# Expert FFN tile loop: weight splitting, tile transposes and prefetch DMAs rescheduled within each tile's work

A Trainium2 kernel in raw Bass, reviewed for correctness before it was run.

## The reference

~~~python
import numpy as np
import jax
import jax.numpy as jnp
def _softmax(x, axis=-1):
    return jax.nn.softmax(x, axis=axis)
def _gelu(x):
    return jax.nn.gelu(x, approximate=True)
def _silu(x):
    return jax.nn.silu(x)
def _sigmoid(x):
    return jax.nn.sigmoid(x)
def _layernorm(x, axis=-1, eps=1e-05):
    m = jnp.mean(x, axis=axis, keepdims=True)
    v = jnp.var(x, axis=axis, keepdims=True)
    return (x - m) / jnp.sqrt(v + eps)
def _scatter_add(tgt, idx, src, axis=0):
    return tgt.at[idx].add(src)
def _segment_sum(src, seg, n):
    return jax.ops.segment_sum(src, seg, n)
kernel_name = 'mk_xattn_ffn_d1_seqx_r4_7b0150'
def setup_inputs(seed: int=0):
    np.random.seed(seed)
    _w = jnp.asarray
    def _rec_inputs():
        import jax
        import jax.numpy as jnp
        _rk = jax.random.key(seed)
        x = 7.22e-05 + 1 * jax.random.normal(jax.random.fold_in(_rk, 1), (8, 256, 256), jnp.float32)
        _lenS = 256 - jax.random.randint(jax.random.fold_in(_rk, 7), (8,), 0, max(1, 256 // 4) + 1, jnp.int32)
        _lenS2 = 256 - jax.random.randint(jax.random.fold_in(_rk, 8), (8,), 0, max(1, 256 // 4) + 1, jnp.int32)
        _ctx_1024P = jax.random.normal(jax.random.fold_in(_rk, 11), (8, 16, 256), jnp.float32)
        _ctx_1024c = jax.random.dirichlet(jax.random.fold_in(_rk, 511), 0.3 * jnp.ones((16,), jnp.float32), (8, 256))
        _ctx_1024t = jnp.einsum('bsk,bkd->bsd', _ctx_1024c, _ctx_1024P)
        _ctx_1024t = _ctx_1024t * jax.lax.rsqrt(jnp.mean(jnp.square(_ctx_1024t)) + 1e-12) * 0.953939
        ctx_1024 = 4.13588e-05 + 0.999923 * (_ctx_1024t + 0.3 * jax.random.normal(jax.random.fold_in(_rk, 611), (8, 256, 256), jnp.float32))
        _validS = jnp.arange(256)[None, :] < _lenS[:, None]
        _validS2 = jnp.arange(256)[None, :] < _lenS2[:, None]
        _causal = jnp.tril(jnp.ones((256, 256), dtype=bool))
        mask_BxS2_bf1 = jnp.ones((8, 256), dtype=bool)
        mask_BxSxS2_bf1 = jnp.ones((8, 256, 256), dtype=bool)
        return (x, ctx_1024, mask_BxS2_bf1, mask_BxSxS2_bf1)
    x, ctx_1024, mask_BxS2_bf1, mask_BxSxS2_bf1 = _rec_inputs()
    def _L0_xattn_setup():
        import jax, jax.numpy as jnp
        import numpy as np
        N, L, E, H = (4, 512, 256, 16)
        D = E // H
        key = jax.random.key(seed)
        ks = jax.random.split(key, 8)
        s = 1.0 / np.sqrt(E)
        return {'Q': jax.random.normal(ks[0], (N, L, E), jnp.float32), 'K': jax.random.normal(ks[1], (N, L, E), jnp.float32), 'V': jax.random.normal(ks[2], (N, L, E), jnp.float32), 'Wq': jax.random.normal(ks[3], (E, E), jnp.float32) * s, 'Wk': jax.random.normal(ks[4], (E, E), jnp.float32) * s, 'Wv': jax.random.normal(ks[5], (E, E), jnp.float32) * s, 'Wo': jax.random.normal(ks[6], (E, E), jnp.float32) * s, 'bo': jax.random.normal(ks[7], (E,), jnp.float32) * s, 'padding_mask': jnp.ones((N, L), dtype=bool), 'attention_mask': jnp.ones((N, L, L), dtype=bool)}
    _L0_xattn_all = _L0_xattn_setup()
    _L0_xattn_in = {k: v for k, v in _L0_xattn_all.items() if k in ('Wq', 'Wk', 'Wv', 'Wo', 'bo')}
    del _L0_xattn_all
    def _L0_ffn_setup():
        import jax, jax.numpy as jnp
        import numpy as np
        D_MODEL = 256
        N_EXPERTS = 8
        TOP_K = 2
        FFN_HIDDEN = 4 * D_MODEL
        key = jax.random.key(seed)
        ks = jax.random.split(key, 6)
        def xavier(k, shape):
            fan_in, fan_out = (shape[-2], shape[-1])
            lim = jnp.sqrt(6.0 / (fan_in + fan_out))
            return jax.random.uniform(k, shape, jnp.float32, -lim, lim)
        x = jax.random.normal(ks[0], (4, 512, D_MODEL), jnp.float32)
        w_gate = xavier(ks[1], (N_EXPERTS, D_MODEL))
        W1 = xavier(ks[2], (N_EXPERTS, D_MODEL, FFN_HIDDEN))
        b1 = jnp.zeros((N_EXPERTS, FFN_HIDDEN), jnp.float32)
        W2 = xavier(ks[3], (N_EXPERTS, FFN_HIDDEN, D_MODEL))
        b2 = jnp.zeros((N_EXPERTS, D_MODEL), jnp.float32)
        return {'x': x, 'w_gate': w_gate, 'W1': W1, 'b1': b1, 'W2': W2, 'b2': b2}
    _L0_ffn_all = _L0_ffn_setup()
    _L0_ffn_in = {k: v for k, v in _L0_ffn_all.items() if k in ('w_gate', 'W1', 'b1', 'W2', 'b2')}
    del _L0_ffn_all
    return {'x': x, 'ctx_1024': ctx_1024, 'mask_BxS2_bf1': mask_BxS2_bf1, 'mask_BxSxS2_bf1': mask_BxSxS2_bf1, 'L0_xattn_Wq': _L0_xattn_in['Wq'], 'L0_xattn_Wk': _L0_xattn_in['Wk'], 'L0_xattn_Wv': _L0_xattn_in['Wv'], 'L0_xattn_Wo': _L0_xattn_in['Wo'], 'L0_xattn_bo': _L0_xattn_in['bo'], 'L0_ffn_w_gate': _L0_ffn_in['w_gate'], 'L0_ffn_W1': _L0_ffn_in['W1'], 'L0_ffn_b1': _L0_ffn_in['b1'], 'L0_ffn_W2': _L0_ffn_in['W2'], 'L0_ffn_b2': _L0_ffn_in['b2']}
def reference(x, ctx_1024, mask_BxS2_bf1, mask_BxSxS2_bf1, L0_xattn_Wq, L0_xattn_Wk, L0_xattn_Wv, L0_xattn_Wo, L0_xattn_bo, L0_ffn_w_gate, L0_ffn_W1, L0_ffn_b1, L0_ffn_W2, L0_ffn_b2):
    import jax
    import jax.numpy as jnp
    def _L0_xattn_ref(Q, K, V, Wq, Wk, Wv, Wo, bo, padding_mask, attention_mask):
        import jax, jax.numpy as jnp
        import numpy as np
        N, L, E, H = (4, 512, 256, 16)
        D = E // H
        n, lq, e = Q.shape
        q = jnp.einsum('nle,fe->nlf', Q, Wq).reshape(n, lq, H, D).transpose(0, 2, 1, 3)
        k = jnp.einsum('nle,fe->nlf', K, Wk).reshape(n, -1, H, D).transpose(0, 2, 1, 3)
        v = jnp.einsum('nle,fe->nlf', V, Wv).reshape(n, -1, H, D).transpose(0, 2, 1, 3)
        attn = jnp.einsum('nhqd,nhkd->nhqk', q, k) / jnp.sqrt(jnp.asarray(D, q.dtype))
        neg_inf = jnp.asarray(-jnp.inf, attn.dtype)
        attn = jnp.where(padding_mask[:, None, :, None], attn, neg_inf)
        attn = jnp.where(attention_mask[:, None], attn, neg_inf)
        p = jax.nn.softmax(attn, axis=-1)
        out = jnp.einsum('nhqk,nhkd->nhqd', p, v)
        out = out.transpose(0, 2, 1, 3).reshape(n, lq, e)
        return jnp.einsum('nle,fe->nlf', out, Wo) + bo
    def _L0_ffn_ref(x, w_gate, W1, b1, W2, b2):
        import jax, jax.numpy as jnp
        import numpy as np
        D_MODEL = 256
        N_EXPERTS = 8
        TOP_K = 2
        FFN_HIDDEN = 4 * D_MODEL
        B, S, D = x.shape
        flat_x = x.reshape(-1, D)
        gate = jax.nn.softmax(flat_x @ w_gate.T, axis=-1)
        topk_scores, topk_idx = jax.lax.top_k(gate, TOP_K)
        cw = (jax.nn.one_hot(topk_idx, N_EXPERTS, dtype=flat_x.dtype) * topk_scores[..., None]).sum(axis=1)
        h = jax.nn.gelu(jnp.einsum('td,edh->teh', flat_x, W1) + b1, approximate=False)
        y = jnp.einsum('teh,ehd->ted', h, W2) + b2
        out = jnp.einsum('ted,te->td', y, cw)
        return out.reshape(B, S, D)
    x = x + _L0_xattn_ref(_layernorm(x, axis=-1), ctx_1024, ctx_1024, L0_xattn_Wq, L0_xattn_Wk, L0_xattn_Wv, L0_xattn_Wo, L0_xattn_bo, mask_BxS2_bf1, mask_BxSxS2_bf1)
    x = x + _L0_ffn_ref(_layernorm(x, axis=-1), L0_ffn_w_gate, L0_ffn_W1, L0_ffn_b1, L0_ffn_W2, L0_ffn_b2)
    return x
_drawn_inputs = setup_inputs
def setup_inputs(seed=0):
    import zlib
    import numpy as np
    out = dict(_drawn_inputs(seed))
    spreads = {'L0_ffn_b1': (0.0, 0.1), 'L0_ffn_b2': (0.0, 0.1)}
    factors = {}
    for name, (base, spread) in spreads.items():
        noise = np.random.default_rng([zlib.crc32(name.encode()), seed]).standard_normal(out[name].shape)
        drawn = base * np.exp(spread * noise) if base else spread * noise
        out[name] = jnp.asarray(drawn.astype(out[name].dtype))
    for name, factor in factors.items():
        out[name] = (out[name] * factor).astype(out[name].dtype)
    return out
~~~

## The kernel before

This version passed the check below.

Parts that the change does not touch are left out, as marked.

~~~python
from contextlib import ExitStack
import numpy as np
import concourse.bass as bass
from concourse import mybir
F32 = mybir.dt.float32
F32R = mybir.dt.float32r
BF16 = mybir.dt.bfloat16
U8 = mybir.dt.uint8
I32 = mybir.dt.int32
I16 = mybir.dt.int16
ALU = mybir.AluOpType
ACT = mybir.ActivationFunctionType
AX = mybir.AxisListType
P = 128
LN_EPS = 1e-5
BIG = 2.0 ** 100
FAR = 2.0 ** 17
class Step:
    def __init__(self, ctx, nc, name, by=1):
        self.sem, self.by, self.count, self.waited = ctx.enter_context(nc.semaphore(name)), by, 0, {}
    def did(self, instruction):
        instruction.then_inc(self.sem, self.by)
        self.count += self.by
def need(engine, step, count=None):
    count = step.count if count is None else count
    if count > step.waited.get(engine, 0):
        engine.wait_ge(step.sem, count)
# ... lines 28 to 57 left out
def build(nc, x, ctxT, pad, pad_c_in, mask, maskT, WqT_in, WkT_in, WvT_in, WoT_in, bo, wgT_in, W1, b1T_in, W2, b2, out):
    pe, dve, act, pool, sp = nc.tensor, nc.vector, nc.scalar, nc.gpsimd, nc.sync
    NB, L, E = x.shape
    NE, _, F = W1.shape
    D = 16
    H = E // D
    TT = L // P
    KC = E // P
    NT = NB * TT
    HALF = 4 * D
    MQ = H * HALF // P
    MF = F // P
    OQ = 4
    OS = P // OQ
    SCALE = 1.0 / float(np.sqrt(D))
    TS = 256
    TOP = 2
    REGION = NT * P + TS
    EXTRA = (TOP * NT * P - NE) // TS
    NTILE = NE + EXTRA
    MORE = NT * P // TS - 1
    assert TT == 2 and KC == 2 and H == 16 and MQ == 8
    x_d = x.rearrange("n (t p) e -> n p t e", p=P)
    c_d = ctxT.rearrange("n (k p) l -> n p k l", p=P)
# ... lines 82 to 84 left out
    lists = nc.dram_tensor("lists", [NE * REGION, E], F32, kind="Internal").ap()
    results = nc.dram_tensor("results", [NTILE * TS, E], F32, kind="Internal").ap()
    top = ExitStack()
    with top:
        def step(name, by=1):
            return Step(top, nc, name, by)
        def sb(ctx, name, shape, dt=F32):
            return ctx.enter_context(nc.sbuf_tensor(name, shape, dt))
# ... lines 93 to 105 left out
        A = ExitStack()
        bank = [A.enter_context(nc.psum_tensor(f"bank{i}", [P, 512], F32)) for i in range(8)]
        s1_bank, s2_bank, pv_bank = bank[0:2], bank[2:4], bank[4]
        MISC = (5, 6, 7)
# ... lines 110 to 135 left out
        Q = [sb(A, f"Q{i}", [P, MQ, L], F32R) for i in range(3)]
        K = [sb(A, f"K{i}", [P, MQ, L], F32R) for i in range(3)]
        V = [sb(A, f"V{i}", [P, TT, H, OS]) for i in range(3)]
# ... lines 139 to 289 left out
        OT = [[sb(A, f"OT{i}{q}", [P, L]) for q in range(H // OQ)] for i in range(2)]
# ... lines 291 to 312 left out
        def turn_rows(source, src, tag, dst):
# ... lines 314 to 327 left out
            if len(dst) == 2:
                parts(v, dst[0][:], dst[1][:])
            else:
                act_misc.did(act.activation(dst[0][:], v, ACT.Copy))
            give(b)
# ... lines 333 to 345 left out
        def product(o, lhs, rhs):
# ... lines 347 to 349 left out
            return i
        def norm(n, which, src, dst, last_read):
            need(dve, pool_ln)
            for t in range(TT):
                dve_ln.did(dve.bn_stats(stats[which][:, t], src[:, t]))
            yield
            need(dve, dve_ln)
            for t in range(TT):
                dve_ln.did(dve.bn_aggr(mv[which][:, t], stats[which][:, t]))
            need(pool, dve_ln)
            pool_ln.did(pool.tensor_scalar(ve[which][:], mv[which][:, :, 1], LN_EPS, None, ALU.add))
            need(pool, pool_ln)
            pool_ln.did(pool.tensor_tensor(rstd[which][:], ve[which][:], half[:], ALU.pow))
            here = pool_ln.count
            yield
# ... lines 365 to 367 left out
            for t in range(TT):
                dve_ln.did(dve.tensor_scalar(dst[:, t], src[:, t], mv[which][:, t, 0:1], rstd[which][:, t:t + 1],
                                             ALU.subtract, ALU.mult))
            here = ((dve_ln, dve_ln.count),)
            yield
            made[("xn", "x2n")[which], n] = here
        def norm1(n):
            need(dve, ld_x[n % 2])
# ... lines 376 to 380 left out
        def masks(n):
# ... lines 382 to 404 left out
            dve_misc.did(dve.tensor_tensor(nanb[:, n * TT:(n + 1) * TT], free_[:], free_[:], ALU.subtract))
        def project(n, which, w, src):
            tag = (("x", "c")[which], n)
            while tag not in made:
                yield
# ... lines 410 to 419 left out
            need(dve, pe_misc, here)
            parts(bank[b][:].rearrange("p (k l) -> p k l", k=KC), flat[which][0][:], flat[which][1][:])
            give(b)
            here = ((act_misc, act_misc.count), (dve_misc, dve_misc.count))
            yield
            made[("q", "k")[which], n] = here
        def heads_rows(n, which, pick, m0, dst):
            tag = (("q", "k")[which], n)
            while tag not in made:
                yield
            b = yield from claim()
            yield from wait_made(tag)
            for m in range(m0, m0 + 2):
                chunk, s = divmod(2 * m, P // D)
                for part in range(2):
                    i = pe.matmul(bank[b][:, (m - m0) * L:(m - m0 + 1) * L], pick[part][:, s:s + 2].rearrange(
                        "p s c d -> p (s c d)"), flat[which][part][:, chunk, :], start=(part == 0), stop=(part == 1))
            pe_misc.did(i)
            here = pe_misc.count
# ... lines 439 to 592 left out
        def route(n):
# ... lines 594 to 640 left out
            T = slice(n * TT, (n + 1) * TT)
# ... lines 642 to 718 left out
        NG = NB * H
        going = []
        for g in range(min(starts), max(starts) + 2 * H):
# ... lines 722 to 731 left out
            if 0 <= g - LAG2 < NG:
                exponentials(g - LAG2)
            if 0 <= g - LAGV < NG and (g - LAGV) % OQ == OQ - 1:
                copy_out(g - LAGV)
            going = [p for p in going if next(p, "end") != "end"]
            for piece in starts.get(g, []):
                p = piece()
                if next(p, "end") != "end":
                    going.append(p)
        assert not going
        with nc.tensor.If(hidden_keys):
            pe.write(masked=True)
        with nc.tensor.Else():
            pe.write(masked=False)
        pe = nc.tensor
        A.close()
        for engine in (sp, act, dve, pe, pool):
            for stage in (act_bq, dve_bk, dve_lo, pe_misc, dve_misc, act_misc, pe_pv, pe_s2, act_exp, dve_ln, dve_gate, dve_ot, pool_ln,
                          pool_x2):
                need(engine, stage)
        w1_in.append(sb(top, "w1_in1", [P, KC, F]))
        w2_in.append(sb(top, "w2_in1", [P, MF, E]))
        W1p = [[sb(top, f"W1p{i}{q}", [P, KC, F], F32R) for q in range(2)] for i in range(2)]
        W2p = [[sb(top, f"W2p{i}{q}", [P, MF, E], F32R) for q in range(2)] for i in range(2)]
        b2_in = [sb(top, f"b2_in{i}", [P, E]) for i in range(3)]
        b1c = [sb(top, f"b1c{i}", [P, MF]) for i in range(2)]
        xg = [sb(top, f"xg{i}", [P, TS // P, E]) for i in range(2)]
        xgT = [[sb(top, f"xgT{i}{q}", [P, KC, TS], F32R) for q in range(2)] for i in range(2)]
        hf = [sb(top, f"hf{i}", [P, 2, TS]) for i in range(2)]
        hp = [[sb(top, f"hp{i}{q}", [P, MF, TS], F32R) for q in range(2)] for i in range(2)]
        y = [sb(top, f"y{i}", [P, TS // P, E]) for i in range(2)]
        x_bank = [top.enter_context(nc.psum_tensor("x_bank", [P, 512], F32))]
        h_bank = [top.enter_context(nc.psum_tensor(f"h_bank{i}", [P, 2, TS], F32)) for i in range(4)]
        y_bank = [top.enter_context(nc.psum_tensor(f"y_bank{i}", [P, TS // P, E], F32)) for i in range(2)]
        n_bank = top.enter_context(nc.psum_tensor("n_bank", [P, NE], F32))
        count = sb(top, "count", [P, NE])
        steps = sb(top, "steps", [P, NE, MORE])
        extra = sb(top, "extra", [P, NE])
        prod = sb(top, "prod", [P, NE, NE])
        pre = sb(top, "pre", [P, NE])
        upto = sb(top, "upto", [P, NE])
        last = sb(top, "last", [P, 1])
        number = sb(top, "number", [P, EXTRA])
        over_ = sb(top, "over_", [P, EXTRA, NE])
        past = sb(top, "past", [P, EXTRA, NE])
        tile_e = sb(top, "tile_e", [P, EXTRA])
        tile_s = sb(top, "tile_s", [P, EXTRA])
        table = sb(top, "table", [P, 2, EXTRA], I32)
        zrow = sb(top, "zrow", [P, NE], I32)
        place_ = sb(top, "place_", [P, NT, NE])
        beyond = sb(top, "beyond", [P, NT, NE])
        shift = sb(top, "shift", [P, 2, NE])
        low = sb(top, "low", [P, NT])
        is_k = sb(top, "is_k", [P, 2, NT, NE])
        picked = sb(top, "picked", [P, NT, NE])
        found = sb(top, "found", [P, 2, NT])
        gates = sb(top, "gates", [P, 2, NT])
        index = sb(top, "index", [P, 2, NT], I32)
        dve_r, pool_r, pe_r = step("dve_r"), step("pool_r"), step("pe_r")
        ld_xg = [step(f"ld_xg{i}", 16) for i in range(2)]
        ld_b2 = [step(f"ld_b2{i}", 16) for i in range(3)]
        act_w, dve_w1, dve_w2 = step("act_w"), step("dve_w1"), step("dve_w2")
        pe_xg, act_xg, dve_xg = step("pe_xg"), step("act_xg"), step("dve_xg")
        pe_h, act_h, dve_h = step("pe_h"), step("act_h"), step("dve_h")
        pe_y, dve_y = step("pe_y"), step("dve_y")
        dve_b1, act_b1, act_hi = step("dve_b1"), step("act_b1"), step("act_hi")
        st_y = step("st_y", 16)
        ld_r = [step(f"ld_r{i}", 16) for i in range(4)]
        dve_o = step("dve_o")
        st_out = step("st_out", 16)
        for k in range(MORE):
            pool_r.did(pool.memset(steps[:, :, k:k + 1], float(TS * (k + 1))))
        for k in range(EXTRA):
            pool_r.did(pool.memset(number[:, k:k + 1], float(k)))
        def tables():
            def row(v, shape):
                return v.rearrange("p (o e) -> p o e", o=1).to_broadcast(shape)
            def col(v, shape):
                return v.rearrange("p (e o) -> p e o", o=1).to_broadcast(shape)
            pe_r.did(pe.matmul(n_bank[:], onesb[:], run[:], start=True, stop=True))
            need(dve, pe_r)
            need(dve, pool_r)
            dve_r.did(dve.tensor_copy(count[:], n_bank[:]))
            yield
            need(dve, dve_r)
            dve_r.did(dve.tensor_tensor(zrow[:], count[:], base[:], ALU.add))
            yield
            need(dve, dve_r)
            dve_r.did(dve.tensor_tensor(steps[:], col(count[:], [P, NE, MORE]), steps[:], ALU.is_gt))
            yield
            need(dve, dve_r)
            dve_r.did(dve.tensor_reduce(extra[:], steps[:], AX.X, ALU.add))
            yield
            need(dve, dve_r)
            dve_r.did(dve.tensor_tensor(prod[:], row(extra[:], [P, NE, NE]), less[:], ALU.mult))
            yield
            need(dve, dve_r)
            dve_r.did(dve.tensor_reduce(pre[:], prod[:], AX.X, ALU.add))
            yield
            need(dve, dve_r)
            dve_r.did(dve.tensor_tensor(upto[:], pre[:], extra[:], ALU.add))
            yield
            need(dve, dve_r)
            dve_r.did(dve.tensor_scalar(last[:], upto[:, NE - 1:NE], -1.0, None, ALU.add))
            yield
            need(dve, dve_r)
            dve_r.did(dve.tensor_scalar(number[:], number[:], last[:], None, ALU.min))
            yield
            need(dve, dve_r)
            full = [P, EXTRA, NE]
            dve_r.did(dve.tensor_tensor(over_[:], row(upto[:], full), col(number[:], full), ALU.is_le))
            yield
            need(dve, dve_r)
            dve_r.did(dve.tensor_reduce(tile_e[:], over_[:], AX.X, ALU.add))
            yield
            need(dve, dve_r)
            dve_r.did(dve.tensor_tensor(past[:], over_[:], row(extra[:], full), ALU.mult))
            yield
            need(dve, dve_r)
            dve_r.did(dve.tensor_reduce(tile_s[:], past[:], AX.X, ALU.add))
            yield
            need(dve, dve_r)
            dve_r.did(dve.tensor_tensor(tile_s[:], number[:], tile_s[:], ALU.subtract))
            yield
            need(dve, dve_r)
            dve_r.did(dve.tensor_scalar(tile_s[:], tile_s[:], 1.0, float(TS), ALU.add, ALU.mult))
            yield
            need(dve, dve_r)
            dve_r.did(dve.scalar_tensor_tensor(table[:, 0], tile_e[:], float(REGION), tile_s[:], ALU.mult, ALU.add))
            yield
            need(dve, dve_r)
            dve_r.did(dve.tensor_copy(table[:, 1], tile_e[:]))
            yield
            need(dve, dve_r)
            table_done.append(dve_r.count)
            bt = base[:].rearrange("p (o e) -> p o e", o=1).to_broadcast([P, NT, NE])
            dve_r.did(dve.tensor_tensor(place_[:], place[:], bt, ALU.subtract))
            yield
            need(dve, dve_r)
            dve_r.did(dve.tensor_scalar(shift[:, 0], base[:], TS / REGION, None, ALU.mult))
            yield
            need(dve, dve_r)
            dve_r.did(dve.tensor_scalar(shift[:, 1], pre[:], float(TS), float((NE - 1) * TS), ALU.mult, ALU.add))
            yield
            need(dve, dve_r)
            dve_r.did(dve.tensor_tensor(shift[:, 1], shift[:, 1], shift[:, 0], ALU.subtract))
            yield
            need(dve, dve_r)
            dve_r.did(dve.tensor_scalar(beyond[:], place_[:], float(TS), None, ALU.is_ge))
            yield
            need(dve, dve_r)
            wide = [P, NT, NE]
            dve_r.did(dve.tensor_tensor(beyond[:], beyond[:], row(shift[:, 1], wide), ALU.mult))
            yield
            need(dve, dve_r)
            dve_r.did(dve.tensor_tensor(place_[:], place_[:], row(shift[:, 0], wide), ALU.add))
            yield
            need(dve, dve_r)
            dve_r.did(dve.tensor_tensor(place_[:], place_[:], beyond[:], ALU.add))
            yield
            need(dve, dve_r)
            dve_r.did(dve.scalar_tensor_tensor(beyond[:], chosen[:], -FAR, place[:], ALU.mult, ALU.add))
            yield
            need(dve, dve_r)
            dve_r.did(dve.tensor_reduce(low[:], beyond[:], AX.X, ALU.min))
            yield
            need(dve, dve_r)
            dve_r.did(dve.tensor_tensor(is_k[:, 0], beyond[:], col(low[:], wide), ALU.is_equal))
            yield
            need(dve, dve_r)
            dve_r.did(dve.tensor_tensor(is_k[:, 1], chosen[:], is_k[:, 0], ALU.subtract))
            yield
            need(dve, dve_r)
            for k in range(TOP):
                dve_r.did(dve.tensor_tensor(picked[:], is_k[:, k], place_[:], ALU.mult))
                yield
                need(dve, dve_r)
                dve_r.did(dve.tensor_reduce(found[:, k], picked[:], AX.X, ALU.add))
                yield
                need(dve, dve_r)
                dve_r.did(dve.tensor_copy(index[:, k], found[:, k]))
                yield
                need(dve, dve_r)
                dve_r.did(dve.tensor_tensor(picked[:], is_k[:, k], weight[:], ALU.mult))
                yield
                need(dve, dve_r)
                dve_r.did(dve.tensor_reduce(gates[:, k], picked[:], AX.X, ALU.add))
                yield
                need(dve, dve_r)
        W1_d = W1.rearrange("e (k p) f -> e p k f", p=P)
        W2_d = W2.rearrange("e (m p) d -> e p m d", p=P)
        b2_d = b2.rearrange("(o e) d -> o e d", o=1)
        where = {}
        def load_weights(i):
            k = i % 2
            if i < NE:
                w1, w2, bb = W1_d[i], W2_d[i], b2_d[:, i, :]
            else:
                e = where[i][1]
                w1, w2 = (w[bass.ds(e, 1)].rearrange("o p a b -> (o p) a b") for w in (W1_d, W2_d))
                bb = b2_d[:, bass.ds(e, 1), :].rearrange("o u d -> o (u d)")
            if i > 1:
                need(sp, dve_w1)
            ld_w1[k].did(sp.dma_start(w1_in[k][:], w1))
            if i > 1:
                need(sp, dve_w2)
            ld_w2[k].did(sp.dma_start(w2_in[k][:], w2))
            need(sp, dve_y)
            ld_b2[i % 3].did(sp.dma_start(b2_in[i % 3][:], bb.to_broadcast([P, E])))
        def load_rows(i):
            k = i % 2
            if i >= NE:
                need(sp, dve_r, table_done[0])
                where[i] = (sp.value_load(table[0:1, 0, i - NE:i - NE + 1], min_val=0, max_val=NE * REGION - TS),
                            sp.value_load(table[0:1, 1, i - NE:i - NE + 1], min_val=0, max_val=NE - 1))
            if i == 0:
                need(sp, st_list[0])
                need(sp, st_list[1])
                need(sp, st_zero)
                ld_b2[0].did(sp.dma_start(b2_in[0][:], b2_d[:, 0, :].to_broadcast([P, E])))
            if i == NE:
                need(sp, ld_xg[0])
                need(sp, ld_xg[1])
                for e in range(NE):
                    z = sp.value_load(zrow[0:1, e:e + 1], min_val=e * REGION, max_val=e * REGION + REGION - TS)
                    st_zero.did(sp.dma_start(lists[bass.ds(z, TS), :].rearrange("(t p) e -> p t e", p=P), zero[:]))
                need(sp, st_zero)
            rows_ = lists[i * REGION:i * REGION + TS, :] if i < NE else lists[bass.ds(where[i][0], TS), :]
            need(sp, pe_xg)
            ld_xg[k].did(sp.dma_start(xg[k][:], rows_.rearrange("(t p) e -> p t e", p=P)))
        def split(i, which, part):
            src, dst, ld, stage, reader = ((w1_in, W1p, ld_w1, dve_w1, pe_h), (w2_in, W2p, ld_w2, dve_w2, pe_y))[which]
            k = i % 2
            n = src[k].shape[1] // 2
            c = slice(part * n, (part + 1) * n)
            need(act, ld[k])
            need(act, reader)
            act_w.did(act.activation(dst[k][0][:, c], src[k][:, c], ACT.Copy))
            yield
            need(dve, ld[k])
            need(dve, reader)
            need(dve, act_w)
            stage.did(dve.tensor_tensor(dst[k][1][:, c], src[k][:, c], dst[k][0][:, c].bitcast(F32), ALU.subtract))
        def turn_tile(i):
            k = i % 2
            need(pe, ld_xg[k])
            need(pe, dve_xg)
            for kc in range(KC):
                for t in range(TS // P):
                    ins = pe.transpose(x_bank[0][:, kc * TS + t * P:kc * TS + (t + 1) * P],
                                       xg[k][:, t, kc * P:(kc + 1) * P], ident[:])
            pe_xg.did(ins)
            need(act, pe_xg)
            need(act, pe_h)
            v = x_bank[0][:].rearrange("p (k l) -> p k l", k=KC)
            act_xg.did(act.activation(xgT[k][0][:], v, ACT.Copy))
            need(dve, act_xg)
            dve_xg.did(dve.tensor_tensor(xgT[k][1][:], v, xgT[k][0][:].bitcast(F32), ALU.subtract))
        def bias1(i):
            if i < NE:
                return b1T[:, i * MF:(i + 1) * MF]
            e = dve.value_load(table[0:1, 1, i - NE:i - NE + 1], min_val=0, max_val=NE - 1)
            need(dve, act_h)
            need(dve, act_b1)
            dve_b1.did(dve.tensor_copy(b1c[i % 2][:], b1T[:, bass.ds(e * MF, MF)]))
            return b1c[i % 2][:]
        def hidden(i, pair):
            k = i % 2
            b = h_bank[pair]
            need(pe, act_h, max(act_h.count - 6, 0))
            if pair == 0:
                need(pe, dve_w1)
                need(pe, dve_xg)
            for u in range(2):
                m = 2 * pair + u
                terms = [(kc, a, c) for kc in range(KC) for a, c in ((0, 0), (0, 1), (1, 0))]
                for j, (kc, a, c) in enumerate(terms):
                    ins = pe.matmul(b[:, u, :], W1p[k][a][:, kc, m * P:(m + 1) * P], xgT[k][c][:, kc, :],
                                    start=(j == 0), stop=(j == len(terms) - 1))
            pe_h.did(ins)
        def gelu(i, pair, bias):
            need(act, pe_h, i * (MF // 2) + pair + 1)
            need(act, dve_h, max(dve_h.count - 1, 0))
            need(act, act_hi, max(act_hi.count - 1, 0))
            need(act, dve_b1)
            for u in range(2):
                m = 2 * pair + u
                act_h.did(act.activation(hf[pair % 2][:, u], h_bank[pair][:, u], ACT.Gelu, bias=bias[:, m:m + 1]))
        def hidden_parts(i, pair):
            k = i % 2
            c = slice(2 * pair, 2 * pair + 2)
            need(act, act_h)
            need(act, pe_y)
            act_hi.did(act.activation(hp[k][0][:, c], hf[pair % 2][:], ACT.Copy))
            need(dve, act_hi)
            dve_h.did(dve.tensor_tensor(hp[k][1][:, c], hf[pair % 2][:], hp[k][0][:, c].bitcast(F32), ALU.subtract))
        def outputs(i, t):
            k = i % 2
            need(pe, dve_h, h_done[i])
            need(pe, dve_w2, 2 * (i + 1))
            need(pe, dve_y)
            terms = [(m, a, c) for m in range(MF) for a, c in ((0, 0), (0, 1), (1, 0))]
            for j, (m, a, c) in enumerate(terms):
                ins = pe.matmul(y_bank[k][:, t, :], hp[k][a][:, m, t * P:(t + 1) * P], W2p[k][c][:, m, :],
                                start=(j == 0), stop=(j == len(terms) - 1))
            if t == TS // P - 1:
                pe_y.did(ins)
        def store(i):
            k = i % 2
            need(dve, pe_y, i + 1)
            need(dve, ld_b2[i % 3])
            need(dve, st_y)
            for t in range(TS // P):
                dve_y.did(dve.tensor_tensor(y[k][:, t], y_bank[k][:, t], b2_in[i % 3][:], ALU.add))
            need(act, dve_y)
            st_y.did(act.dma_start(results[i * TS:(i + 1) * TS, :].rearrange("(t p) e -> p t e", p=P), y[k][:]))
        h_done = {}
        table_done = []
        load_weights(1)
        load_rows(0)
        load_rows(1)
        for j, which in ((0, 0), (0, 1), (1, 0)):
            for part in range(2):
                for _ in split(j, which, part):
                    pass
        need(act, pe_misc)
        act_b1.did(act.activation(b1c[0][:, 0:1], b1T[:, 0:1], ACT.Gelu))
        turn_tile(0)
        working = tables()
        for i in range(NTILE + 1):
            if i < NTILE:
                bias = bias1(i)
                for pair in range(MF // 2):
                    hidden(i, pair)
                    gelu(i, pair, bias)
                    which, j = (1, i) if pair < 2 else (0, i + 1)
                    s = split(j, which, pair % 2) if 0 < i and j < NTILE else iter(())
                    hidden_parts(i, pair)
                    next(s, None)
                    next(s, None)
                    for _ in range(2):
                        next(working, None)
                h_done[i] = dve_h.count
            if i + 1 < NTILE:
                turn_tile(i + 1)
            if i:
                for t in range(TS // P):
                    outputs(i - 1, t)
                store(i - 1)
            if i + 2 < NTILE:
                load_rows(i + 2)
                load_weights(i + 2)
        got = [[sb(top, f"got{k}{j}", [P, E]) for j in range(4)] for k in range(TOP)]
        need(pool, st_y)
        need(pool, dve_r)
        def gather(T):
            need(pool, dve_o)
            for k in range(TOP):
                ld_r[T % 4].did(pool.indirect_dma_start(
                    out=got[k][T % 4][:], out_offset=None, in_=results,
                    in_offset=bass.IndirectOffsetOnAxis(ap=index[:, k, T:T + 1], axis=0)))
        for T in range(3):
            gather(T)
        for T in range(NT):
            if T + 3 < NT:
                gather(T + 3)
            need(dve, ld_r[T % 4])
            for k in range(TOP):
                need(dve, dve_o)
                dve_o.did(dve.scalar_tensor_tensor(x2[:, T], got[k][T % 4][:], gates[:, k, T:T + 1], x2[:, T],
                                                   ALU.mult, ALU.add))
            if T % 4 == 3:
                need(sp, dve_o)
                st_out.did(sp.dma_start(out_d[:, T - 3:T + 1], x2[:, T - 3:T + 1]))
        need(sp, st_out)
def kernel(x, ctx_1024, mask_BxS2_bf1, mask_BxSxS2_bf1, L0_xattn_Wq, L0_xattn_Wk, L0_xattn_Wv, L0_xattn_Wo,
           L0_xattn_bo, L0_ffn_w_gate, L0_ffn_W1, L0_ffn_b1, L0_ffn_W2, L0_ffn_b2):
    import concourse.bacc as bacc
    from concourse.bass_utils import run_bass_kernel_spmd
    tokens, p = mask_BxS2_bf1.size, P
    named = dict(x=x, ctxT=ctx_1024.transpose(0, 2, 1), pad=mask_BxS2_bf1,
                 pad_c_in=mask_BxS2_bf1.reshape(tokens // p, p).T, mask=mask_BxSxS2_bf1,
                 maskT=mask_BxSxS2_bf1.transpose(0, 2, 1), WqT_in=L0_xattn_Wq.T, WkT_in=L0_xattn_Wk.T,
                 WvT_in=L0_xattn_Wv.T, WoT_in=L0_xattn_Wo.T, bo=L0_xattn_bo, wgT_in=L0_ffn_w_gate.T, W1=L0_ffn_W1,
                 b1T_in=L0_ffn_b1.reshape(-1, p).T, W2=L0_ffn_W2, b2=L0_ffn_b2)
    nc = bacc.Bacc("TRN2", target_bir_lowering=False, num_devices=1)
    arrays, args = {}, {}
    for name, a in named.items():
        a = np.ascontiguousarray(a)
        if a.dtype == bool:
            a = a.view(np.uint8)
        arrays[f"in_{name}"] = a
        args[name] = nc.dram_tensor(f"in_{name}", a.shape, mybir.dt.from_np(a.dtype), kind="ExternalInput").ap()
    out = nc.dram_tensor("out_0", np.shape(x), F32, kind="ExternalOutput").ap()
    build(nc, out=out, **args)
    r = run_bass_kernel_spmd(nc, [arrays], core_ids=[0])
    return r.results[0]["out_0"]
~~~

## The change

The change aims to start each tile's preparation earlier, so that DMA and PE wait less between tiles. The next tile's W1 split moves to the first two pairs and the current tile's W2 split to the last two. The next tile's transpose runs after pair 1, and the row and weight loads for tile i+2 are issued after pairs 2 and 3, before the output matmuls of tile i-1. The SP waits for weight buffers become explicit counts, so that a load waits only for the split that last read its slot.

~~~diff
--- before.py
+++ after.py
@@ -930,12 +930,12 @@
                 e = where[i][1]
                 w1, w2 = (w[bass.ds(e, 1)].rearrange("o p a b -> (o p) a b") for w in (W1_d, W2_d))
                 bb = b2_d[:, bass.ds(e, 1), :].rearrange("o u d -> o (u d)")
             if i > 1:
-                need(sp, dve_w1)
+                need(sp, dve_w1, 2 * (i - 1))
             ld_w1[k].did(sp.dma_start(w1_in[k][:], w1))
             if i > 1:
-                need(sp, dve_w2)
+                need(sp, dve_w2, 2 * (i - 1))
             ld_w2[k].did(sp.dma_start(w2_in[k][:], w2))
             need(sp, dve_y)
             ld_b2[i % 3].did(sp.dma_start(b2_in[i % 3][:], bb.to_broadcast([P, E])))
         def load_rows(i):
@@ -1063,25 +1063,26 @@
                 bias = bias1(i)
                 for pair in range(MF // 2):
                     hidden(i, pair)
                     gelu(i, pair, bias)
-                    which, j = (1, i) if pair < 2 else (0, i + 1)
+                    which, j = (0, i + 1) if pair < 2 else (1, i)
                     s = split(j, which, pair % 2) if 0 < i and j < NTILE else iter(())
                     hidden_parts(i, pair)
                     next(s, None)
                     next(s, None)
                     for _ in range(2):
                         next(working, None)
+                    if pair == 1 and i + 1 < NTILE:
+                        turn_tile(i + 1)
+                    if pair == 2 and i + 2 < NTILE:
+                        load_rows(i + 2)
+                    if pair == 3 and i + 2 < NTILE:
+                        load_weights(i + 2)
                 h_done[i] = dve_h.count
-            if i + 1 < NTILE:
-                turn_tile(i + 1)
             if i:
                 for t in range(TS // P):
                     outputs(i - 1, t)
                 store(i - 1)
-            if i + 2 < NTILE:
-                load_rows(i + 2)
-                load_weights(i + 2)
         got = [[sb(top, f"got{k}{j}", [P, E]) for j in range(4)] for k in range(TOP)]
         need(pool, st_y)
         need(pool, dve_r)
         def gather(T):
~~~

## The check

The check is the build for the chip, then a run in the instruction-level simulator with its race detector on. The run must end, and the outputs must be finite and agree with the reference within bounds. The ways it can end:

A. it passes
B. a data race: two accesses to the same memory (SBUF, PSUM or DRAM) that nothing orders, a PSUM bank conflict among them
C. a semaphore race: a wait that different increments can meet, or an increment or clear that is not ordered with a wait and can change what the wait sees
D. deadlock or hang: instructions wait on each other for ever, whether the build finds the cycle, the simulator stops, or the run times out
E. NaN or inf turns up in an output or on the way
F. wrong values: finite, but they differ from the reference by more than the check allows
G. a read of memory that was never written or still holds another tile's data, or an access out of bounds
H. the build refuses the kernel: no space, an operand or instruction that the hardware rules do not allow, or a check of the builder such as low-precision accumulation
I. the chip stops the program with an error

## The review, before the run

Sizes: NE=8, EXTRA=(4096-8)//256=15, NTILE=23, and four pairs per tile.

**b2_in / ld_b2 / dve_y (least trusted).** There are three slots. `load_weights(i + 2)` writes `b2_in[(i+2)%3]`, which is the same slot as `b2_in[(i-1)%3]`. `store(i - 1)` reads that slot.

Before the change, `store(i - 1)` was emitted ahead of `load_weights(i + 2)`. `need(sp, dve_y)` then took a count that included that store. Now the load is emitted at pair 3, ahead of `outputs(i - 1)` and `store(i - 1)`. `need(sp, dve_y)` still uses the count at emission, so it covers stores only up to i-2.

Trip i=1:
- `load_rows(0)` put b2[0] into `b2_in[0]`, and `ld_b2[0].count` is 16.
- At pair 3, `load_weights(3)` runs `need(sp, dve_y)` with count 0, so there is no wait. It issues a second DMA into `b2_in[0]`, and the count becomes 32.
- `store(0)` is emitted next. `need(dve, ld_b2[i % 3])` now waits for 32.

Two consequences follow:
- **Write after write.** The only wait on `ld_b2[0]` is in `store(0)`, after both DMAs were issued. Nothing waits on the first b2 DMA's own semaphore before SP issues the second into the same bytes. The Trainium skill's "DMA: Bandwidth & Descriptors" says that sharing an engine and queue does not order two DMAs; only the completion semaphore does. Slots 1 (loads 1 and 4) and 2 (loads 2 and 5) are the same: nothing waits on the first load's own semaphore before the second is issued. From load 6 on, the `dve_y` wait includes a store that waited for the slot's previous load.
- **Wrong bias.** `store(0)` adds tile 3's b2 to tile 0. Tiles 0 to 19 all take the bias of the tile three later. b2 is drawn with spread 0.1, so an expert mismatch gives errors near 0.14 times the gate. If the overlapping DMAs are tolerated, the values should still fail.

**w1_in.** `load_weights(i+2)` waits for `dve_w1` ≥ 2(i+1), which is exactly both W1 halves of tiles 0..i. DVE waits for `act_w`, so ACT's read is covered too. Safe.

**w2_in.** The split of tile i finishes emission at pair 3, before the load. `dve_w2` ≥ 2(i+1) covers it. Safe.

**W1p.** The split of i+1 at pair 0 waits for `pe_h` including `hidden(i,0)`, hence all of tile i-1, which last read this slot. Tile 1 is pre-split, so trip 0 without splits is right. Safe.

**W2p and hp.** The last reader is `outputs(i-2)`, emitted in trip i-1. `need(act, reader)` and `need(act, pe_y)` include it. `outputs(i)` waits for `dve_w2` = 2(i+1). Safe.

**xg, x_bank, xgT.** `turn_tile(i+1)` after pair 1 waits for its row load and for `dve_xg` of tile i. The ACT write waits for `pe_h` past tile i-1, and DVE follows through `act_xg`. `load_rows(i+2)` waits for `pe_xg`, which includes tile i's transposes. Safe.

**h_bank.** At `hidden(i,pair)`, `act_h.count - 6` equals 8(i-1)+2(pair+1), which is the previous gelu on that bank. Unchanged. The eight PSUM banks are separate.

**Tables.** `load_rows(8)` now comes at trip 6, pair 2, after 54 steps of `tables()`. `table_done` is set at the 18th. `where[8]` is set before `load_weights(8)` uses it. Safe.

**Deadlock.** SP waits only on work emitted earlier, such as `turn_tile(i+1)`, the W2 split of tile i, and older stores. PE, ACT and DVE wait on loads from earlier trips; DVE in `store(i - 1)` waits also for the b2 load emitted before it in the same trip. No cycle was found.

**Semaphore ambiguity.** `ld_b2[0]` ≥ 32 needs every increment of both DMAs, so the wait has one meaning. No operand shape, dtype or allocation changed.

The b2 slot fails either way. The question is whether the detector flags two SP-queue DMA writes with no wait on the first one's own semaphore between them before the values are compared. Since completion is the only documented ordering, a race report comes first more likely than not.

A 2%, B 56%, C 3%, D 1%, E 1%, F 35%, G 1%, H 0.5%, I 0.5%.

Forecast: B.

## The result

The version gave wrong values.

~~~text
output 0 (8, 256, 256): relative error 6.321e-02 (under 2e-2 is asked for); farthest at (0, 5, 252): 0.7950311899185181 for 0.25146615505218506
~~~

## The repair

A later version passed the same check. Against the failing version:

~~~diff
--- before.py
+++ after.py
@@ -747,19 +747,19 @@
         A.close()
         for engine in (sp, act, dve, pe, pool):
             for stage in (act_bq, dve_bk, dve_lo, pe_misc, dve_misc, act_misc, pe_pv, pe_s2, act_exp, dve_ln, dve_gate, dve_ot, pool_ln,
                           pool_x2):
                 need(engine, stage)
         w1_in.append(sb(top, "w1_in1", [P, KC, F]))
         w2_in.append(sb(top, "w2_in1", [P, MF, E]))
         W1p = [[sb(top, f"W1p{i}{q}", [P, KC, F], F32R) for q in range(2)] for i in range(2)]
         W2p = [[sb(top, f"W2p{i}{q}", [P, MF, E], F32R) for q in range(2)] for i in range(2)]
-        b2_in = [sb(top, f"b2_in{i}", [P, E]) for i in range(3)]
+        b2_in = [sb(top, f"b2_in{i}", [P, E]) for i in range(4)]
         b1c = [sb(top, f"b1c{i}", [P, MF]) for i in range(2)]
         xg = [sb(top, f"xg{i}", [P, TS // P, E]) for i in range(2)]
         xgT = [[sb(top, f"xgT{i}{q}", [P, KC, TS], F32R) for q in range(2)] for i in range(2)]
         hf = [sb(top, f"hf{i}", [P, 2, TS]) for i in range(2)]
         hp = [[sb(top, f"hp{i}{q}", [P, MF, TS], F32R) for q in range(2)] for i in range(2)]
         y = [sb(top, f"y{i}", [P, TS // P, E]) for i in range(2)]
         x_bank = [top.enter_context(nc.psum_tensor("x_bank", [P, 512], F32))]
         h_bank = [top.enter_context(nc.psum_tensor(f"h_bank{i}", [P, 2, TS], F32)) for i in range(4)]
         y_bank = [top.enter_context(nc.psum_tensor(f"y_bank{i}", [P, TS // P, E], F32)) for i in range(2)]
@@ -783,19 +783,19 @@
         shift = sb(top, "shift", [P, 2, NE])
         low = sb(top, "low", [P, NT])
         is_k = sb(top, "is_k", [P, 2, NT, NE])
         picked = sb(top, "picked", [P, NT, NE])
         found = sb(top, "found", [P, 2, NT])
         gates = sb(top, "gates", [P, 2, NT])
         index = sb(top, "index", [P, 2, NT], I32)
         dve_r, pool_r, pe_r = step("dve_r"), step("pool_r"), step("pe_r")
         ld_xg = [step(f"ld_xg{i}", 16) for i in range(2)]
-        ld_b2 = [step(f"ld_b2{i}", 16) for i in range(3)]
+        ld_b2 = [step(f"ld_b2{i}", 16) for i in range(4)]
         act_w, dve_w1, dve_w2 = step("act_w"), step("dve_w1"), step("dve_w2")
         pe_xg, act_xg, dve_xg = step("pe_xg"), step("act_xg"), step("dve_xg")
         pe_h, act_h, dve_h = step("pe_h"), step("act_h"), step("dve_h")
         pe_y, dve_y = step("pe_y"), step("dve_y")
         dve_b1, act_b1, act_hi = step("dve_b1"), step("act_b1"), step("act_hi")
         st_y = step("st_y", 16)
         ld_r = [step(f"ld_r{i}", 16) for i in range(4)]
         dve_o = step("dve_o")
         st_out = step("st_out", 16)
@@ -931,19 +931,19 @@
                 w1, w2 = (w[bass.ds(e, 1)].rearrange("o p a b -> (o p) a b") for w in (W1_d, W2_d))
                 bb = b2_d[:, bass.ds(e, 1), :].rearrange("o u d -> o (u d)")
             if i > 1:
                 need(sp, dve_w1, 2 * (i - 1))
             ld_w1[k].did(sp.dma_start(w1_in[k][:], w1))
             if i > 1:
                 need(sp, dve_w2, 2 * (i - 1))
             ld_w2[k].did(sp.dma_start(w2_in[k][:], w2))
             need(sp, dve_y)
-            ld_b2[i % 3].did(sp.dma_start(b2_in[i % 3][:], bb.to_broadcast([P, E])))
+            ld_b2[i % 4].did(sp.dma_start(b2_in[i % 4][:], bb.to_broadcast([P, E])))
         def load_rows(i):
             k = i % 2
             if i >= NE:
                 need(sp, dve_r, table_done[0])
                 where[i] = (sp.value_load(table[0:1, 0, i - NE:i - NE + 1], min_val=0, max_val=NE * REGION - TS),
                             sp.value_load(table[0:1, 1, i - NE:i - NE + 1], min_val=0, max_val=NE - 1))
             if i == 0:
                 need(sp, st_list[0])
                 need(sp, st_list[1])
@@ -958,24 +958,25 @@
                 need(sp, st_zero)
             rows_ = lists[i * REGION:i * REGION + TS, :] if i < NE else lists[bass.ds(where[i][0], TS), :]
             need(sp, pe_xg)
             ld_xg[k].did(sp.dma_start(xg[k][:], rows_.rearrange("(t p) e -> p t e", p=P)))
         def split(i, which, part):
             src, dst, ld, stage, reader = ((w1_in, W1p, ld_w1, dve_w1, pe_h), (w2_in, W2p, ld_w2, dve_w2, pe_y))[which]
             k = i % 2
             n = src[k].shape[1] // 2
             c = slice(part * n, (part + 1) * n)
+            read_ = (MF // 2, 1)[which] * max(i - 1, 0)
             need(act, ld[k])
-            need(act, reader)
+            need(act, reader, read_)
             act_w.did(act.activation(dst[k][0][:, c], src[k][:, c], ACT.Copy))
             yield
             need(dve, ld[k])
-            need(dve, reader)
+            need(dve, reader, read_)
             need(dve, act_w)
             stage.did(dve.tensor_tensor(dst[k][1][:, c], src[k][:, c], dst[k][0][:, c].bitcast(F32), ALU.subtract))
         def turn_tile(i):
             k = i % 2
             need(pe, ld_xg[k])
             need(pe, dve_xg)
             for kc in range(KC):
                 for t in range(TS // P):
                     ins = pe.transpose(x_bank[0][:, kc * TS + t * P:kc * TS + (t + 1) * P],
@@ -1033,22 +1034,22 @@
             terms = [(m, a, c) for m in range(MF) for a, c in ((0, 0), (0, 1), (1, 0))]
             for j, (m, a, c) in enumerate(terms):
                 ins = pe.matmul(y_bank[k][:, t, :], hp[k][a][:, m, t * P:(t + 1) * P], W2p[k][c][:, m, :],
                                 start=(j == 0), stop=(j == len(terms) - 1))
             if t == TS // P - 1:
                 pe_y.did(ins)
         def store(i):
             k = i % 2
             need(dve, pe_y, i + 1)
-            need(dve, ld_b2[i % 3])
+            need(dve, ld_b2[i % 4])
             need(dve, st_y)
             for t in range(TS // P):
-                dve_y.did(dve.tensor_tensor(y[k][:, t], y_bank[k][:, t], b2_in[i % 3][:], ALU.add))
+                dve_y.did(dve.tensor_tensor(y[k][:, t], y_bank[k][:, t], b2_in[i % 4][:], ALU.add))
             need(act, dve_y)
             st_y.did(act.dma_start(results[i * TS:(i + 1) * TS, :].rearrange("(t p) e -> p t e", p=P), y[k][:]))
         h_done = {}
         table_done = []
         load_weights(1)
         load_rows(0)
         load_rows(1)
         for j, which in ((0, 0), (0, 1), (1, 0)):
             for part in range(2):
~~~

## Which parts matter

Each of these was run through the same check:

- the repair without its part at lines 972 to 972 (from `need(dve, reader)`) of the failing version: passed the check
- only the part of the repair at lines 940 to 940 (from `ld_b2[i % 3].did(sp.dma_start(b2_in[i % 3][:], bb.to_broadcast([P, E])`) of the failing version: was refused by the build ("IndexError: list index out of range /   line 1127, in kernel: build(nc, out=out, **args) /   line 1079, in build: load_weights(i + 2)")
- only the part of the repair at lines 1042 to 1045 (from `need(dve, ld_b2[i % 3])`) of the failing version: was refused by the build ("IndexError: list index out of range /   line 1127, in kernel: build(nc, out=out, **args) /   line 1084, in build: store(i - 1)")
- the repair without its part at lines 756 to 756 (from `b2_in = [sb(top, f"b2_in{i}", [P, E]) for i in range(3)]`) of the failing version: was refused by the build ("IndexError: list index out of range /   line 1128, in kernel: build(nc, out=out, **args) /   line 1080, in build: load_weights(i + 2)")
- the repair without its part at lines 792 to 792 (from `ld_b2 = [step(f"ld_b2{i}", 16) for i in range(3)]`) of the failing version: was refused by the build ("IndexError: list index out of range /   line 1128, in kernel: build(nc, out=out, **args) /   line 1080, in build: load_weights(i + 2)")
- the repair without its part at lines 940 to 940 (from `ld_b2[i % 3].did(sp.dma_start(b2_in[i % 3][:], bb.to_broadcast([P, E])`) of the failing version: read memory that it had not written, or went out of bounds ("RuntimeError: Attempt to read data for sbuf tensor b2_in3 (id: 136) accessed memory that's potentially conflicting with /   - K0 (line 92, ")

## Why

The fault is the place where `load_weights(i + 2)` now stands, set against three bias slots. The load writes `b2_in[i % 3]` for tile i+2, and (i+2)%3 equals (i-1)%3. `store(i - 1)` reads that same slot. The old loop emitted `store(i - 1)` first, and `need(sp, dve_y)` without a count then covered it. The changed loop emits the load after pair 3, ahead of `outputs(i - 1, t)` and `store(i - 1)`. The same `need(sp, dve_y)` now covers stores only up to i-2.

Count it at trip i = 1:
- `load_rows(0)` has loaded tile 0's bias into `b2_in[0]`, so `ld_b2[0].count` is 16.
- At pair 3, `load_weights(3)` waits for `dve_y` at count 0, which is no wait. It issues a second DMA into `b2_in[0]`, and the count becomes 32.
- `store(0)` is emitted next. `need(dve, ld_b2[i % 3])` takes the current count, 32, so DVE waits for tile 3's bias and adds it to tile 0.

The load exists for i+2 < 23, so it is emitted in trips 1 to 20 ahead of `store(i - 1)`. Tiles 0 to 19 therefore use the bias of the tile three places later. The values are wrong wherever the two tiles have different experts. This does not depend on timing, because the reader waits for the wrong load. The reading is therefore ordered and finite.

The reference draws b2 with a spread of 0.1, so two experts' rows differ by about 0.14 before the gate. A relative error of 6.321e-02 and a largest difference of about 0.54 are of that kind. The exact figures were not recomputed.

The repair uses four slots. `load_weights(i + 2)` then writes slot (i+2)%4 = (i-2)%4. The last reader of that slot is `store(i - 2)`, emitted in trip i-1, and `need(sp, dve_y)` covers it. The wait in each store counts only its own tile's load and the earlier ones in that slot. The load also follows a store that had waited for the slot's previous load, so the two writes become ordered as well. This is a cure.

The bias parts belong together: the two allocations with `range(4)`, the write with `i % 4`, and the wait and the read in `store`. The runs agree. Leaving out either allocation gives an IndexError. The write alone and the `store` lines alone give one too. Leaving out the write makes a store read `b2_in3`, which nothing has loaded. The tool then finds bytes that conflict with `K0`.

The `read_` lines in `split` are a separate matter. They replace the full count of `reader` with a count that ends at tile i-2, the last reader of that W1p or W2p slot. That loosens the W1p waits and leaves the W2p waits at the count they already had. The run without the DVE line passed. The ACT line was not run by itself, but a looser wait cannot change which bias is added.

The evidence does not settle one point. Between the first two loads of each slot nothing waits on the first load's own semaphore, and the detector reported nothing. The output does not say whether it counts the SP queue, or the waits on later loads from that queue, as an order. Emitting the bias load after `store(i - 1)`, with three slots kept, should also work; it was not run.

## On a chip

Yes, it would do harm on a chip: the code makes the store wait for the later load's full semaphore count, so it would add the wrong bias there too. For the first two loads of each slot, the Trainium skill's "DMA: Bandwidth & Descriptors" says one queue does not order two DMAs' writes, and nothing waits on the first load's own semaphore before the second is issued. Whether the waits on later loads from that queue order the two indirectly is left open here. No chip run is shown.

## The review in hindsight

The review found the cause and worked it out correctly: the shared slot, the wait for 32, and tiles 0 to 19 taking the bias three tiles later. It then chose another letter, B at 56% over F at 35%.

The step that went wrong is "Since completion is the only documented ordering, a race report comes first more likely than not." It took a rule about the chip's DMA as the rule of the simulator's detector. Nothing in the code shows how the detector treats two writes from one queue. The race rested on three pairs of loads, by the review's own count, and on that unknown.

The wrong bias rested on emission order alone and reached twenty tiles. The reading by DVE was ordered after both loads by `need(dve, ld_b2[i % 3])`, so the reader itself raced with nothing. That made F the outcome with fewer assumptions behind it.

Its statements that the W1p, W2p, w1_in and w2_in waits are safe agree with the repair, which leaves the w1_in and w2_in counts as they are and loosens only the W1p waits in `split`.

## What to carry to other kernels

When a prefetch moves ahead of a consumer in program order, recount the slots of every buffer that the prefetch fills, small ones like a bias included: here the distance grew by one tile and three slots became too few. A wait that takes the current count at emission can change its meaning when code moves: here the writer's wait no longer covers the reader, and the reader's wait now takes in a later load. Such a fault can be fully ordered at the reader and show up as wrong values, with no race report.
